# A change to a kernel

A Trainium2 kernel in raw Bass. Each change is traced through the code before it is run; then its result is given, and at the end why.

## The inputs

From the reference program:

~~~python
kernel_name = 'mk_adaln_ffn_d1_seqx_r4_6849df'
_drawn_inputs = setup_inputs
def setup_inputs(seed: int=0):
    np.random.seed(seed)
    _w = jnp.asarray
    def _rec_inputs():
        import jax
        import jax.numpy as jnp
        _rk = jax.random.key(seed)
        x = -7.109e-05 + 0.9999 * jax.random.normal(jax.random.fold_in(_rk, 1), (8, 256, 512), jnp.float32)
        _lenS = 256 - jax.random.randint(jax.random.fold_in(_rk, 7), (8,), 0, max(1, 256 // 4) + 1, jnp.int32)
        _lenS2 = 256 - jax.random.randint(jax.random.fold_in(_rk, 8), (8,), 0, max(1, 256 // 4) + 1, jnp.int32)
        itok_B_0_6 = jax.random.randint(jax.random.fold_in(_rk, 11), (8,), 0, 7, jnp.int32)
        return (x, itok_B_0_6)
    x, itok_B_0_6 = _rec_inputs()
    def _L0_cond_setup():
        import jax, jax.numpy as jnp
        import numpy as np
        B, T, D_IN, D_OUT = (16, 512, 512, 512)
        N_ADAPTERS, RANK = (8, 16)
        key = jax.random.key(seed)
        k_x, k_w, k_a, k_b, k_s, k_idx = jax.random.split(key, 6)
        x = jax.random.normal(k_x, (B, T, D_IN), dtype=jnp.float32)
        W = jax.random.normal(k_w, (D_OUT, D_IN), dtype=jnp.float32) * (1.0 / np.sqrt(D_IN))
        A = jax.random.normal(k_a, (N_ADAPTERS, RANK, D_IN), dtype=jnp.float32) * 0.02
        Bm = jax.random.normal(k_b, (N_ADAPTERS, D_OUT, RANK), dtype=jnp.float32) * 0.02
        scalings = jnp.ones((N_ADAPTERS,), dtype=jnp.float32)
        adapter_idx = jax.random.randint(k_idx, (B,), 0, N_ADAPTERS, dtype=jnp.int32)
        return {'x': x, 'W': W, 'A': A, 'Bm': Bm, 'scalings': scalings, 'adapter_idx': adapter_idx}
    _L0_cond_all = _L0_cond_setup()
    _L0_cond_in = {k: v for k, v in _L0_cond_all.items() if k in ('W', 'A', 'Bm', 'scalings')}
    del _L0_cond_all
    def _L0_ffn_setup():
        import jax, jax.numpy as jnp
        import numpy as np
        B, S, D = (4, 512, 512)
        E, K, M = (8, 2, 256)
        key = jax.random.key(seed)
        k0, k1, k2, k3, k4 = jax.random.split(key, 5)
        d_scale = D ** (-0.5)
        m_scale = M ** (-0.5)
        return {'x': jax.random.normal(k0, (B, S, D), jnp.float32), 'w_gate': jax.random.normal(k1, (D, E), jnp.float32) * d_scale, 'wi_0': jax.random.normal(k2, (E, D, M), jnp.float32) * d_scale, 'wi_1': jax.random.normal(k3, (E, D, M), jnp.float32) * d_scale, 'wo': jax.random.normal(k4, (E, M, D), jnp.float32) * m_scale}
    _L0_ffn_all = _L0_ffn_setup()
    _L0_ffn_in = {k: v for k, v in _L0_ffn_all.items() if k in ('w_gate', 'wi_0', 'wi_1', 'wo')}
    del _L0_ffn_all
    return {'x': x, 'itok_B_0_6': itok_B_0_6, 'L0_cond_W': _L0_cond_in['W'], 'L0_cond_A': _L0_cond_in['A'], 'L0_cond_Bm': _L0_cond_in['Bm'], 'L0_cond_scalings': _L0_cond_in['scalings'], 'L0_ffn_w_gate': _L0_ffn_in['w_gate'], 'L0_ffn_wi_0': _L0_ffn_in['wi_0'], 'L0_ffn_wi_1': _L0_ffn_in['wi_1'], 'L0_ffn_wo': _L0_ffn_in['wo']}
def setup_inputs(seed=0):
    import zlib
    import numpy as np
    out = dict(_drawn_inputs(seed))
    spreads = {'L0_cond_scalings': (1.0, 0.543)}
    factors = {}
    for name, (base, spread) in spreads.items():
        noise = np.random.default_rng([zlib.crc32(name.encode()), seed]).standard_normal(out[name].shape)
        drawn = base * np.exp(spread * noise) if base else spread * noise
        out[name] = jnp.asarray(drawn.astype(out[name].dtype))
    for name, factor in factors.items():
        out[name] = (out[name] * factor).astype(out[name].dtype)
    return out
~~~

## The kernel

This version passes the check below. Parts that the changes do not touch are left out, as marked.

~~~python
import numpy as np
import concourse.bass as bass
from concourse import mybir
from concourse.alu_op_type import AluOpType as ALU
F32, F32R = mybir.dt.float32, mybir.dt.float32r
BF16, I32, U32 = mybir.dt.bfloat16, mybir.dt.int32, mybir.dt.uint32
ACT = mybir.ActivationFunctionType
AX = mybir.AxisListType
P = 128
BATCHES, SEQ, D = 8, 256, 512
TOKENS = BATCHES * SEQ
KD = D // P
ADAPTERS, RANK = 8, 16
EXPERTS, TOP, M = 8, 2, 256
KM = M // P
GROUPS = 3
AROWS = GROUPS * 2 * RANK
ROWS = AROWS + 2 * EXPERTS
THIRD = 2 * RANK
PIECES = KD + KM
PAIRS = PIECES // 2
BLOCKS = TOKENS // P
ENTRIES = BLOCKS * TOP
TILES = TOP * TOKENS // P + EXPERTS - 1
VALUES = 5
Y_RING, Y_SLOTS = 3, 4
SCRATCH = 4096
WARM = 9
EARLY_TILES = YG_SLOTS = GROUP = 4
EARLY_PAIRS = 3 * PAIRS
LATE_PAIRS = {-1: (9,), 0: (10, 11), 1: (12, 13), 2: (14, 15), 3: (16, 17), 4: (18, 19), 5: (20,), 6: (21,), 7: (22,), 8: (23,)}
FIRST_TILE = [TILES - min(TILES, (min(EXPERTS - e, TOP) * TOKENS + (P - 1) * (EXPERTS - e)) // P) for e in range(EXPERTS)]
FIRST_TILE[EXPERTS - 1] = TILES - BLOCKS
FIRST_TILE[EXPERTS - 2] = TILES - 2 * BLOCKS
C_EXPERT = 0
C_THR = C_EXPERT + EXPERTS
C_TILE = C_THR + BLOCKS
C_BASE = C_TILE + 40
C_SUM = C_BASE + 40
C_BLOCK = C_SUM + BLOCKS * EXPERTS
C_ROW = C_BLOCK + ENTRIES
C_GATE = C_ROW + 1
C_ADAPTER = C_GATE + EXPERTS
C_SAME = C_ADAPTER + 1
C_IOTA = C_SAME + 2 * RANK
C_TILE2 = C_IOTA + 2 * P
C_UPPER = C_TILE2 + 2 * TILES
C_INDEX = C_UPPER + P
C_SCALING = C_INDEX + BATCHES
C_W_GATE = C_SCALING + ADAPTERS
C_EYE = C_W_GATE + KD * EXPERTS
C_ALL = C_EYE + EXPERTS
L_IDENT, L_PAD, L_ALL = 0, P, P + 40
def constants(adapter, scalings, w_gate):
# ... lines 55 to 62 left out
    c[AROWS:ROWS, C_GATE:C_GATE + EXPERTS] = np.tile(np.eye(EXPERTS), (2, 1))
# ... lines 64 to 76 left out
def build(nc, xT, x, wT, w, a_all, b_rows, b_all, experts, consts, late_consts, zeros, out):
    y_rows = nc.dram_tensor("y_rows", (TOKENS, D), F32).ap()
    start = nc.sbuf_base + (-nc.sbuf_base) % 64
    def size(shape, dt):
        n = {BF16: 2}.get(dt, 4)
        for s in shape[1:]:
            n *= s
        return n + (-n) % 32
    top = [start]
    def put(name, shape, dt, at=None):
        if at is None:
            at = top[0]
            top[0] += size(shape, dt)
        return nc.alloc_sbuf_tensor_at(name, shape, dt, offset=at)
# ... lines 91 to 100 left out
    top[0] = start + 3 * one_expert + BATCHES * 2 * KD * SEQ * 4
    xa_st = put("xa_st", [AROWS, BATCHES, SEQ], F32R)
    assert top[0] <= start + 6 * one_expert
    top[0] = start + 6 * one_expert
    w_nat = put("w_nat", [P, KD, D], F32, top[0])
# ... lines 106 to 108 left out
    b_nat = put("b_nat", [P, KD, ADAPTERS * RANK], F32)
    assert top[0] <= start + 7 * one_expert
    top[0] = start + 3 * one_expert
# ... lines 112 to 117 left out
    top[0] = start + 7 * one_expert
    wt_hi = put("wt_hi", [P, KD, D], F32R)
    wt_raw = put("wt_raw", [P, KD, D], F32, top[0])
    wt_lo = put("wt_lo", [P, KD, D], F32R)
    y_sb = put("y_sb", [P, Y_SLOTS, D], F32)
    g8 = put("g8", [EXPERTS, D + ADAPTERS * RANK], F32, top[0] - 2 * D * 4)
    assert top[0] <= end_weights
    top[0] = end_weights
    lconst = put("lconst", [P, L_ALL], F32)
    ident, pad_row = lconst[:, L_IDENT:L_IDENT + P], lconst[:, L_PAD:L_PAD + TILES]
# ... lines 128 to 135 left out
    yg = put("yg", [P, YG_SLOTS, D], F32)
    yt_hi = put("yt_hi", [P, 2, KD, P], F32R)
    yt_lo = put("yt_lo", [P, 2, KD, P], F32R)
    inter = put("inter", [P, M], F32)
# ... lines 140 to 143 left out
    top[0] = shared
# ... lines 145 to 176 left out
    place = put("place", [P, EXPERTS, BLOCKS], F32)
# ... lines 178 to 200 left out
    idx_f = put("idx_f", [P, TILES], F32, a_hl_at + 832)
    def const(c, n, rows=P):
        return sconst[0:rows, c:c + n]
    wg = const(C_W_GATE, KD * EXPERTS).rearrange("p (k e) -> p k e", k=KD)
    adapter_b = const(C_INDEX, BATCHES).bitcast(I32)
    scal_b = const(C_SCALING, ADAPTERS, AROWS)
    bank = [nc.alloc_psum_tensor(f"bank{i}", [P, 512], F32) for i in range(8)]
    ps_y = bank[0:Y_RING]
    ps_xa = [bank[3][0:ROWS, 0:SEQ], bank[4][0:ROWS, 0:SEQ]]
    ps_log = [bank[5 + i][:, 0:2 * EXPERTS].rearrange("p (j e) -> p j e", j=2) for i in range(2)]
    ps_g8 = [bank[7][0:EXPERTS], bank[6][0:EXPERTS, 256:256 + ADAPTERS * RANK]]
    ps_wg = bank[5][:, 64:64 + KD * EXPERTS]
    ps_g = bank[6][:, 64:64 + EXPERTS]
    ps_gate = bank[6][0:2 * RANK, 128:128 + BATCHES * EXPERTS]
# ... lines 215 to 218 left out
    ps_h, ps_o = [bank[3], bank[4]], [bank[5], bank[6]]
    ps_yt, ps_it = [bank[7], bank[2]], bank[1]
    S = nc.alloc_semaphore
# ... lines 222 to 228 left out
    y_stored = [S(f"y_stored{i}") for i in range(Y_SLOTS)]
# ... lines 230 to 232 left out
    added = [S("added0"), S("added1")]
    wait_carried = S("wait_carried")
    setup_done, dve_chain, scal_done = S("setup_done"), S("dve_chain"), S("scal_done")
    g8_done, g8_copied = S("g8_done"), S("g8_copied")
    gate_product, gate_copied = S("gate_product"), S("gate_copied")
    w_gate_done, w_gate_hi, w_gate_lo = S("w_gate_done"), S("w_gate_hi"), S("w_gate_lo")
    wt_hi_done, wt_lo_done = S("wt_hi_done"), S("wt_lo_done")
    x_hi_done, x_lo_done = S("x_hi_done"), S("x_lo_done")
    a_hi_done, a_lo_done, a_ready = S("a_hi_done"), S("a_lo_done"), S("a_ready")
    b_hi_done, b_lo_done = S("b_hi_done"), S("b_lo_done")
    xa_done, xl_done, xa_hi_done, xa_lo_done = S("xa_done"), S("xl_done"), S("xa_hi_done"), S("xa_lo_done")
    y_done, y_copied = S("y_done"), S("y_copied")
    logits_done, gap_done, gap_exp_done, chosen_done = S("logits_done"), S("gap_done"), S("gap_exp_done"), S("chosen_done")
    choice_done = S("choice_done")
    rank_done, onehots_done, list_done, tables_done = S("rank_done"), S("onehots_done"), S("list_done"), S("tables_done")
    ones_done, w_hi_done, w_lo_done = S("ones_done"), S("w_hi_done"), S("w_lo_done")
    t_yt, t_yt_hi, t_yt_lo = S("t_yt"), S("t_yt_hi"), S("t_yt_lo")
    t_up, t_silu, t_inter = S("t_up"), S("t_silu"), S("t_inter")
    t_it, t_it_hi, t_it_lo = S("t_it"), S("t_it_hi"), S("t_it_lo")
    t_down, t_scaled = S("t_down"), S("t_scaled")
    T0, T1 = 10, TILES - 1
    assert (T1 - T0) % 2 == 0
    def known(i):
        return isinstance(i, int)
    def ok(i):
        return not known(i) or 0 <= i < TILES
    def steps(engine, body):
        for t in range(-2, T0):
            body(t, t % 2)
        with engine.Fori(T0 // 2, (T1 + 1) // 2) as q:
            body(q * 2, 0)
            body(q * 2 + 1, 1)
        for t in range(T1, TILES + 3):
            body(t, t % 2)
    def pair(u):
        return u // PAIRS, u % PAIRS
    def late_pairs(t):
        return LATE_PAIRS.get(t, ()) if known(t) else ()
    def x_parts(b):
        return b + 2
    def hi(e, i, n=1):
        if not known(e):
            return weights[:, bass.ds(e, 1), i:i + n].rearrange("p e i n -> p (e i n)")
        return weights[:, e, i:i + n].rearrange("p i n -> p (i n)")
    def lo(e, i, n=1):
        return hi(e, PIECES + i, n)
    def loaded(e, i, n=1):
        return raw[e][:, i:i + n].rearrange("p i n -> p (i n)")
    block = nc.Block()
    with block:
        @block.sync
        def _(sp):
            def load_x(b):
                sp.dma_start(x_raw[b][:], xT[b]).then_inc(x_in[b], 16)
            def load_x0(half):
                k = slice(2 * half, 2 * half + 2)
                sp.dma_start(x_raw[0][:, k], xT[0, :, k]).then_inc(x0_in[half], 16)
            def load_wt(k):
                sp.dma_start(wt_raw[:, k], wT[k]).then_inc(wt_in[k], 16)
            def load_pair(e, i):
                sp.dma_start(loaded(e, 2 * i, 2), experts[i][e]).then_inc(pair_in[e][i], 16)
            def load_expert(e):
                for i in range(PAIRS):
                    load_pair(e, i)
            def store_y(tb):
                sp.wait_ge(y_copied, tb + 1)
                sp.dma_start(y_rows[tb * P:(tb + 1) * P, :], y_sb[:, tb % Y_SLOTS]).then_inc(y_stored[tb % Y_SLOTS], 16)
            def start_out(part):
                rows = slice(part * 2 * P, (part + 1) * 2 * P)
                sp.dma_start(out[rows, :], x[rows, :]).then_inc(out_is_x, 16)
            def fill(first, last):
                rows = slice(first * P, last * P)
                sp.dma_start(y_rows[rows, :], x[rows, :]).then_inc(y_filled, 16)
            def group_stored(g):
                for i in range(GROUP):
                    sp.wait_ge(y_stored[i], 16 * (g + 1))
                sp.sem_inc(y_groups, 1)
            load_x0(0)
# ... lines 311 to 314 left out
            load_wt(3)
            sp.dma_start(sconst[:], consts).then_inc(const_in, 16)
            sp.dma_start(w_nat[:], w).then_inc(w_nat_in, 16)
            load_x(1)
            sp.dma_start(b_nat[:], b_all).then_inc(b_nat_in, 16)
            sp.dma_start(a_raw[:], a_all).then_inc(a_in, 16)
            sp.dma_start(b_raw[:], b_rows).then_inc(b_in, 16)
# ... lines 322 to 369 left out
        def _(act):
            def split_x0(half):
                k = slice(2 * half, 2 * half + 2)
                act.wait_ge(x0_in[half], 16)
                nc.scalar.copy(x_hi[0][:, k], x_raw[0][:, k]).then_inc(x_hi_done, 1)
            def split_wt(k):
                act.wait_ge(wt_in[k], 16)
                nc.scalar.copy(wt_hi[:, k], wt_raw[:, k]).then_inc(wt_hi_done, 1)
            def split_x(b):
                act.wait_ge(x_in[b], 16)
                nc.scalar.copy(x_hi[b][:], x_raw[b][:]).then_inc(x_hi_done, 1)
            def scale_xa(b):
                act.wait_ge(xa_done, b + 1)
                if b >= 2:
                    act.wait_ge(logits_done, b - 1)
                    act.wait_ge(xa_lo_done, b - 1)
                nc.scalar.activation(xl[:, b % 2], ps_xa[b % 2], ACT.Copy, scale=scal[:, b:b + 1]).then_inc(xl_done, 1)
                nc.scalar.activation(xa_st[:, b], ps_xa[b % 2][0:AROWS], ACT.Copy, scale=scal[0:AROWS, b:b + 1]).then_inc(xa_hi_done, 1)
            def split_pair(u):
                e, i = pair(u)
                act.wait_ge(pair_in[e][i], 16)
                nc.scalar.copy(hi(e, 2 * i, 2), loaded(e, 2 * i, 2)).then_inc(w_hi_done, 1)
            def copy_y(tb):
                act.wait_ge(y_done, tb + 1)
                if tb >= Y_SLOTS:
                    act.wait_ge(y_stored[tb % Y_SLOTS], 16 * (tb // Y_SLOTS))
                nc.scalar.copy(y_sb[:, tb % Y_SLOTS], ps_y[tb % Y_RING][:]).then_inc(y_copied, 1)
            def copy_b(b):
                act.wait_ge(b_turned, b + 1)
                nc.scalar.copy(b_st[:, b], ps_b).then_inc(b_copied, 1)
            split_x0(0)
            split_wt(0)
# ... lines 402 to 405 left out
            split_x(1)
            act.wait_ge(a_in, 16)
            nc.scalar.copy(a_cat[:, :, :, 0, :], a_raw[:]).then_inc(a_hi_done, 1)
            act.wait_ge(b_in, 16)
            nc.scalar.copy(b_hl[:, 0], b_raw[:]).then_inc(b_hi_done, 1)
            act.wait_ge(g8_done, 1)
            nc.scalar.copy(g8[:, 0:D], ps_g8[0]).then_inc(g8_copied, 1)
            act.wait_ge(g8_done, 2)
            nc.scalar.copy(g8[:, D:], ps_g8[1]).then_inc(g8_copied, 1)
            split_x(2)
            act.wait_ge(w_gate_done, 1)
            for s in range(2):
                final = nc.scalar.copy(a_hl[:, s, :, AROWS:AROWS + EXPERTS], ps_wg.rearrange("p (k e) -> p k e", k=KD))
            final.then_inc(w_gate_hi, 1)
            split_x(3)
            split_x(4)
            act.wait_ge(scal_done, 1)
            scale_xa(0)
            copy_b(0)
# ... lines 425 to 447 left out
            copy_y(5)
            act.wait_ge(gap_done, 1)
            nc.scalar.activation(gap_exp[:], gap[:], ACT.Exp).then_inc(gap_exp_done, 1)
            split_pair(1)
            split_pair(2)
            for tb in range(6, BLOCKS):
                copy_y(tb)
                if tb == 6:
                    nc.scalar.activation(silu_in[:], sconst[:, 0:1], ACT.Silu)
                if tb - 3 < EARLY_PAIRS:
                    split_pair(tb - 3)
            def scale_out(t, par):
                if ok(t - 2):
                    last = known(t) and t - 2 == TILES - 1
                    act.wait_ge(t_down, t - 1)
                    if not (known(t) and t - 2 < 2):
                        act.wait_ge(added[par], (t - par) * 8)
                    i = slice(t - 2, t - 1) if known(t) else bass.ds(t - 2, 1)
                    if last:
                        nc.scalar.activation(scaled[:, par, 0:D // 2], ps_o[par][:, 0:D // 2], ACT.Copy, scale=w_tile[:, i])
                        act.wait_ge(t_down, t)
                        nc.scalar.activation(scaled[:, par, D // 2:D], ps_h[1 - par][:, D // 2:D], ACT.Copy, scale=w_tile[:, i]).then_inc(t_scaled, 1)
                    else:
                        nc.scalar.activation(scaled[:, par], ps_o[par][:], ACT.Copy, scale=w_tile[:, i]).then_inc(t_scaled, 1)
            def high_inter(t, par):
                if ok(t - 1):
                    act.wait_ge(t_it, t)
                    if not (known(t) and t - 1 < 2):
                        act.wait_ge(t_down, t - 2)
                    nc.scalar.copy(it_hi[:, (par + 1) % 2], ps_it[:, 0:M].rearrange("p (k n) -> p k n", k=KM)).then_inc(t_it_hi, 1)
            def step(t, par):
                if ok(t - 1):
                    act.wait_ge(t_up, t)
                    if not (known(t) and t - 1 < 1):
                        act.wait_ge(t_it, t - 1)
                    nc.scalar.activation(inter[:], ps_h[(par + 1) % 2][:, 0:M], ACT.Silu).then_inc(t_silu, 1)
                if ok(t + 1):
                    act.wait_ge(t_yt, t + 2)
                    if not (known(t) and t < 1):
                        act.wait_ge(t_up, t)
                    nc.scalar.copy(yt_hi[:, (par + 1) % 2], ps_yt[(par + 1) % 2][:].rearrange("p (k n) -> p k n", k=KD)).then_inc(t_yt_hi, 1)
                if known(t) and t >= TILES:
                    high_inter(t, par)
                    scale_out(t, par)
                else:
                    scale_out(t, par)
                    high_inter(t, par)
                for u in late_pairs(t):
                    split_pair(u)
            steps(act, step)
        @block.vector
        def _(dve):
            chained = [0]
            def chain(ins):
                chained[0] += 1
                ins.then_inc(dve_chain, 1)
                dve.wait_ge(dve_chain, chained[0])
            V = nc.vector
            V.memset(ones[:], 1.0).then_inc(ones_done, 1)
            V.memset(one8[:], 1.0)
            V.memset(scal[AROWS:ROWS], 1.0)
            def low(out, whole, high):
                return V.tensor_tensor(out, whole, high.bitcast(F32), ALU.subtract)
            def split_x0(half):
                k = slice(2 * half, 2 * half + 2)
                dve.wait_ge(x_hi_done, half + 1)
                low(x_lo[0][:, k], x_raw[0][:, k], x_hi[0][:, k]).then_inc(x_lo_done, 1)
            def split_wt(k):
                dve.wait_ge(wt_hi_done, k + 1)
                low(wt_lo[:, k], wt_raw[:, k], wt_hi[:, k]).then_inc(wt_lo_done, 1)
            def split_x(b):
                dve.wait_ge(x_hi_done, x_parts(b))
                low(x_lo[b][:], x_raw[b][:], x_hi[b][:]).then_inc(x_lo_done, 1)
            def split_pair(u):
                e, i = pair(u)
                dve.wait_ge(w_hi_done, u + 1)
                low(lo(e, 2 * i, 2), loaded(e, 2 * i, 2), hi(e, 2 * i, 2)).then_inc(w_lo_done, 1)
            def split_xa(b):
                dve.wait_ge(xa_hi_done, b + 1)
                rows = slice(THIRD, 2 * THIRD)
                low(xa_st[rows, b], xl[rows, b % 2], xa_st[rows, b]).then_inc(xa_lo_done, 1)
            def choose(b):
                dve.wait_ge(logits_done, b + 1)
                log = ps_log[b % 2]
                V.max(best[:, 2 * b], log[:, 0])
                chain(V.max(best[:, 2 * b + 1], log[:, 1]))
                V.max_index(best_at[:, 2 * b], best[:, 2 * b], log[:, 0])
                V.max_index(best_at[:, 2 * b + 1], best[:, 2 * b + 1], log[:, 1]).then_inc(choice_done, 1)
# ... lines 536 to 552 left out
            V.tensor_reduce(scal[0:AROWS], scal_oh[:], AX.X, ALU.add).then_inc(scal_done, 1)
            V.tensor_copy(upper[:], const(C_UPPER, P)).then_inc(setup_done, 1)
            V.tensor_copy(iota2[:], const(C_IOTA, 2 * P))
            V.tensor_copy(tile2[:], const(C_TILE2, 2 * TILES))
            shape = [P, BATCHES, 2 * RANK]
            V.tensor_scalar(select_r[:, :, 2 * THIRD:4 * THIRD], mask[:].unsqueeze(2).to_broadcast([P, BATCHES, 2 * THIRD]), 0.0, None, ALU.mult)
            for g in (0, 1, 4):
                final = V.tensor_tensor(select_r[:, :, g * THIRD:(g + 1) * THIRD], mask[:].unsqueeze(2).to_broadcast(shape),
                                        const(C_SAME, 2 * RANK).unsqueeze(1).to_broadcast(shape), ALU.mult)
            final.then_inc(b_select, 1)
            split_x(1)
            dve.wait_ge(a_hi_done, 1)
            low(a_cat[:, :, :, 1, :], a_raw[:], a_cat[:, :, :, 0, :]).then_inc(a_lo_done, 1)
            dve.wait_ge(b_hi_done, 1)
            low(b_hl[:, 1], b_raw[:], b_hl[:, 0]).then_inc(b_lo_done, 1)
            split_x(2)
            dve.wait_ge(w_gate_done, 1)
            V.tensor_copy(g_all[:], ps_g).then_inc(gate_copied, 1)
            dve.wait_ge(w_gate_hi, 1)
            for s in range(2):
                final = low(a_hl[:, s, :, AROWS + EXPERTS:ROWS], ps_wg.rearrange("p (k e) -> p k e", k=KD), a_hl[:, s, :, AROWS:AROWS + EXPERTS])
            final.then_inc(w_gate_lo, 1)
            split_x(3)
            dve.wait_ge(gate_product, 1)
            V.tensor_copy(gate[0:2 * RANK].rearrange("p b e -> p (b e)"), ps_gate).then_inc(gate_copied, 1)
            split_x(4)
            split_xa(0)
# ... lines 580 to 635 left out
            def is_slot(out, table, n, at):
                shape = [P, ENTRIES // 2, n, 2]
                return V.tensor_tensor(out, table.rearrange("p (n two) -> p n two", two=2).unsqueeze(1).to_broadcast(shape),
                                       at.rearrange("p (i two) -> p i two", two=2).unsqueeze(2).to_broadcast(shape), ALU.is_equal)
# ... lines 640 to 672 left out
            for u in range(PAIRS):
                split_pair(u)
            dve.wait_ge(list_done, 1)
            dve.wait_ge(late_in, 16)
            chain(V.tensor_copy(sums[:].rearrange("p v t -> p (v t)"), ps_list))
            V.tensor_tensor(w_tile[:], sums[:, 2], sums[:, 3], ALU.add)
# ... lines 679 to 681 left out
            chain(V.tensor_copy(idx_s[:], idx_f[:]))
            V.tensor_scalar(idx_g[:], idx_s[:], TOKENS - 1, None, ALU.bitwise_and).then_inc(tables_done, 1)
            for u in range(PAIRS, EARLY_PAIRS):
                split_pair(u)
            def step(t, par):
                if ok(t - 1):
                    dve.wait_ge(t_silu, t)
                    V.tensor_tensor(inter[:], inter[:], ps_h[(par + 1) % 2][:, M:2 * M], ALU.mult).then_inc(t_inter, 1)
                if ok(t + 1):
                    dve.wait_ge(t_yt_hi, t + 2)
                    s = (par + 1) % 2
                    low(yt_lo[:, s], ps_yt[s][:].rearrange("p (k n) -> p k n", k=KD), yt_hi[:, s]).then_inc(t_yt_lo, 1)
                if ok(t - 1):
                    dve.wait_ge(t_it_hi, t)
                    s = (par + 1) % 2
                    low(it_lo[:, s], ps_it[:, 0:M].rearrange("p (k n) -> p k n", k=KM), it_hi[:, s]).then_inc(t_it_lo, 1)
                for u in late_pairs(t):
                    split_pair(u)
            steps(dve, step)
        @block.gpsimd
        def _(pool):
            def carry_wait():
                pool.sem_inc(wait_carried, 1)
            def adapter_of(b):
                return pool.value_load(adapter_b[0:1, b:b + 1], min_val=0, max_val=ADAPTERS - 1)
            def gather_a(b):
                a = adapter_of(b)
                if b >= 2:
                    pool.wait_ge(xa_done, b - 1)
                shape = [P, KD, GROUPS, 2 * RANK]
                picked_a = a_cat[:, :, bass.ds(a, 1)].rearrange("p k a c r -> p k a (c r)").to_broadcast(shape)
                nc.gpsimd.tensor_copy(a_hl[:, b % 2, :, 0:AROWS].rearrange("p k (g c) -> p k g c", g=GROUPS), picked_a.bitcast(F32)).then_inc(a_ready, 1)
            pool.wait_ge(const_in, 16)
            pool.wait_ge(a_lo_done, 1)
            for b in range(BATCHES):
                gather_a(b)
            pool.dma_start(lconst[:], late_consts).then_inc(late_in, 16)
            for i in range(2):
                pool.dma_start(out[TOKENS + i * P:TOKENS + (i + 1) * P], zeros[i * P:(i + 1) * P]).then_inc(added[i], 16)
            pool.wait_ge(tables_done, 2)
            def gather(t):
                s = t % YG_SLOTS
                if t >= YG_SLOTS:
                    pool.wait_ge(t_yt, t - YG_SLOTS + 1)
                if t < EARLY_TILES:
                    needed = pool.value_load(need_i[0:1, t:t + 1], min_val=1, max_val=BLOCKS // GROUP)
                    pool.wait_ge(y_groups, needed)
                elif t == EARLY_TILES:
                    pool.wait_ge(y_groups, BLOCKS // GROUP)
                carry_wait()
                pool.indirect_dma_start(yg[:, s], None, y_rows, bass.IndirectOffsetOnAxis(idx_g[:, t:t + 1], 0)).then_inc(yg_in[s], 16)
            def scatter(t):
                s = t % 2
                if t >= 1:
                    before = pool.value_load(wait_i[0:1, t:t + 1], min_val=16, max_val=16 * TILES)
                pool.wait_ge(t_scaled, t + 1)
                if t == 0:
                    pool.wait_ge(out_is_x, 16 * BLOCKS // 2)
                pool.wait_ge(added[s], 16 + 16 * (t // 2))
                if t >= 1:
                    pool.wait_ge(added[1 - s], before)
                carry_wait()
                pool.indirect_dma_start(out, bass.IndirectOffsetOnAxis(idx_s[:, t:t + 1], 0), scaled[:, s], None,
                                        compute_op=ALU.add).then_inc(added[s], 16)
            for t in range(EARLY_TILES):
                gather(t)
            for t in range(1, TILES + 3):
                if EARLY_TILES <= t + 3 < TILES:
                    gather(t + 3)
                if 0 <= t - 3:
                    scatter(t - 3)
        @block.tensor
        def _(pe):
            mm = nc.tensor.matmul
            def first_product(b):
                pe.wait_ge(x_lo_done, x_parts(b))
                pe.wait_ge(a_ready, b + 1)
                if b >= 2:
                    pe.wait_ge(xa_hi_done, b - 1)
                for k in range(KD):
                    mm(ps_xa[b % 2], a_hl[:, b % 2, k], x_hi[b][:, k], start=(k == 0), stop=False)
                    final = mm(ps_xa[b % 2], a_hl[:, b % 2, k], x_lo[b][:, k], start=False, stop=(k == KD - 1))
                final.then_inc(xa_done, 1)
            def base(b, j, chunks=range(KD), passes=(0, 1, 2)):
                tb = 2 * b + j
                if b > 0 and chunks[0] == 0:
                    pe.wait_ge(x_lo_done, x_parts(b))
                    if tb >= Y_RING:
                        pe.wait_ge(y_copied, tb - Y_RING + 1)
                cols = slice(j * P, (j + 1) * P)
                for k in chunks:
                    for n in passes:
                        mm(ps_y[tb % Y_RING][:], (x_lo if n == 2 else x_hi)[b][:, k, cols], (wt_lo if n == 1 else wt_hi)[:, k],
                           start=(k == 0 and n == 0), stop=False)
            def base0_high(k):
                pe.wait_ge(x_hi_done, k // 2 + 1)
                pe.wait_ge(wt_hi_done, k + 1)
                base(0, 0, (k,), (0,))
                base(0, 1, (k,), (0,))
            def base0_low(k):
                pe.wait_ge(x_lo_done, k // 2 + 1)
                pe.wait_ge(wt_lo_done, k + 1)
                base(0, 0, (k,), (1, 2))
                base(0, 1, (k,), (1, 2))
            def turn_b(b):
                pe.wait_ge(b_lo_done, 1)
                pe.wait_ge(b_select, 1)
                if b > 0:
                    pe.wait_ge(b_copied, b)
                mm(ps_b, select_r[:, b, 0:AROWS], b_hl[:, 0], start=True, stop=False)
                mm(ps_b, select_r[:, b, 2 * THIRD:5 * THIRD], b_hl[:, 1], start=False, stop=True).then_inc(b_turned, 1)
            def delta(b):
                pe.wait_ge(xa_lo_done, b + 1)
                pe.wait_ge(b_copied, b + 1)
                for j in range(2):
                    mm(ps_y[(2 * b + j) % Y_RING][:], xa_st[:, b, j * P:(j + 1) * P], b_st[:, b], start=False, stop=True).then_inc(y_done, 1)
            def logits(b):
                pe.wait_ge(xl_done, b + 1)
                if b >= 2:
                    pe.wait_ge(choice_done, b - 1)
                for j in range(2):
                    final = mm(ps_log[b % 2][:, j], xl[:, b % 2, j * P:(j + 1) * P], gate[:, b], start=True, stop=True)
                final.then_inc(logits_done, 1)
            pe.wait_ge(ones_done, 1)
            for _ in range(WARM):
# ... lines 807 to 814 left out
            base0_low(3)
            pe.wait_ge(const_in, 16)
            pe.wait_ge(w_nat_in, 16)
            for k in range(KD):
                final = mm(ps_g8[0], wg[:, k], w_nat[:, k], start=(k == 0), stop=(k == KD - 1))
            final.then_inc(g8_done, 1)
            pe.wait_ge(b_nat_in, 16)
            for k in range(KD):
                final = mm(ps_g8[1], wg[:, k], b_nat[:, k], start=(k == 0), stop=(k == KD - 1))
            final.then_inc(g8_done, 1)
            base(1, 0, (0, 1))
            pe.wait_ge(g8_copied, 2)
            for c in range(KD):
                nc.tensor.transpose(ps_wg[:, c * EXPERTS:(c + 1) * EXPERTS], g8[:, c * P:(c + 1) * P], const(C_EYE, EXPERTS, EXPERTS))
            nc.tensor.transpose(ps_g, g8[:, D:], const(C_EYE, EXPERTS, EXPERTS)).then_inc(w_gate_done, 1)
            base(1, 0, (2, 3))
            pe.wait_ge(gate_copied, 1)
            for b in range(BATCHES):
                final = mm(ps_gate[:, b * EXPERTS:(b + 1) * EXPERTS], select[:, b], g_all[:], start=True, stop=True)
            final.then_inc(gate_product, 1)
            pe.wait_ge(w_gate_lo, 1)
            first_product(0)
# ... lines 837 to 870 left out
            mm(ps_rank, upper[:], all_chosen, start=True, stop=True)
            mm(ps_count, ones[:], all_chosen, start=True, stop=True).then_inc(rank_done, 1)
            delta(2)
            base(3, 0)
            base(3, 1)
            delta(3)
            for b in range(4, BATCHES):
                base(b, 0)
                if b == 5:
                    pe.wait_ge(onehots_done, 1)
                    for i in range(ENTRIES):
                        final = mm(ps_list, r_eq[:, i // 2, :, i % 2], q_val[:, i // 2, :, :, i % 2].rearrange("p v t -> p (v t)"), start=(i == 0), stop=(i == ENTRIES - 1))
                    final.then_inc(list_done, 1)
                base(b, 1)
                delta(b)
            def split(e):
                pe.wait_ge(w_lo_done, PAIRS * (e + 1))
            pe.wait_ge(tables_done, 1)
            pe.wait_ge(late_in, 16)
            def expert_of(t):
                return pe.value_load(expert_i[0:1, t:t + 1], min_val=0, max_val=EXPERTS - 1)
            def down_product(out, par, e, n, cols):
                k = n // 3
                left = (it_lo if n % 3 == 1 else it_hi)[:, par, k]
                right = (lo if n % 3 == 2 else hi)(e, KD + k)
                return mm(out[:, cols], left, right[:, cols], start=(n == 0), stop=(n == 3 * KM - 1))
            def down(t, par, e, products):
                for n in products:
                    final = down_product(ps_o[par], par, e, n, slice(0, D))
                if products[-1] == 3 * KM - 1:
                    final.then_inc(t_down, 1)
            def last_down(t, par, e):
                for half in range(2):
                    for n in range(3 * KM):
                        final = down_product((ps_o[par], ps_h[1 - par])[half], par, e, n, slice(half * D // 2, (half + 1) * D // 2))
                    final.then_inc(t_down, 1)
            def step(t, par):
                if ok(t):
                    for e in range(EXPERTS):
                        if FIRST_TILE[e] == t:
                            split(e)
                    e_up = expert_of(t)
                if ok(t - 2):
                    e_down = expert_of(t - 2)
                    pe.wait_ge(t_it_lo, t - 1)
                    if t - 2 >= 2:
                        pe.wait_ge(t_scaled, t - 3)
                    if t < TILES:
                        down(t, par, e_down, range(3 * KM))
                    elif t == TILES:
                        down(t, par, e_down, range(3 * KM - 1))
                    else:
                        last_down(t, par, e_down)
                if ok(t + 1):
                    s = (t + 1) % YG_SLOTS
                    pe.wait_ge(yg_in[s], 16 * ((t + 1) // YG_SLOTS + 1))
                    if t == 0:
                        pe.wait_ge(y_copied, BLOCKS - 1)
                    if t + 1 >= 2:
                        pe.wait_ge(t_yt_lo, t)
                    for k in range(KD):
                        final = nc.tensor.transpose(ps_yt[(t + 1) % 2][:, k * P:(k + 1) * P], yg[:, s, k * P:(k + 1) * P], ident)
                    final.then_inc(t_yt, 1)
                if ok(t - 1):
                    pe.wait_ge(t_inter, t)
                    if t - 1 >= 1:
                        pe.wait_ge(t_it_lo, t - 1)
                    for k in range(KM):
                        final = nc.tensor.transpose(ps_it[:, k * P:(k + 1) * P], inter[:, k * P:(k + 1) * P], ident)
                    final.then_inc(t_it, 1)
                if t == TILES:
                    down(t, par, e_down, range(3 * KM - 1, 3 * KM))
                if ok(t):
                    pe.wait_ge(t_yt_lo, t + 1)
                    if t >= 2:
                        pe.wait_ge(t_inter, t - 1)
                    for k in range(KD):
                        mm(ps_h[par][:], yt_hi[:, par, k], hi(e_up, k), start=(k == 0), stop=False)
                        mm(ps_h[par][:], yt_lo[:, par, k], hi(e_up, k), start=False, stop=False)
                        final = mm(ps_h[par][:], yt_hi[:, par, k], lo(e_up, k), start=False, stop=(k == KD - 1))
                    final.then_inc(t_up, 1)
            for t in range(-2, TILES + 3):
                step(t, t % 2)
def kernel(**inputs):
# ... lines 955 to 976 left out
    for name, v in arrays.items():
        v = np.ascontiguousarray(v)
        given[f"in_{name}"] = v
        aps[name] = nc.dram_tensor(f"in_{name}", v.shape, mybir.dt.from_np(v.dtype), kind="ExternalInput").ap()
    out = nc.dram_tensor("out_0", (TOKENS + 2 * P, D), F32, kind="ExternalOutput").ap()
# ... lines 982 to 985 left out
~~~

## The check

Each version is built for the chip and then run in the instruction-level simulator with its race detector on. The run must end, and the outputs must be finite and agree with the reference within bounds. A version can fail by a data race, a semaphore race, a deadlock, NaN or inf, wrong values, a read of memory that it has not written, or a refusal by the build. The simulator fills memory that was never written with NaN and refuses most reads of bytes that still belong to an earlier tile. The race detector takes semaphore waits and drains, with what follows from them, as order. Queue order serves between TensorE's matmuls and transposes, except in the row-tile case below; on another engine it does not order a compute instruction's write after an earlier compute instruction's read, whatever the distance. It also counts as data races, when nothing orders them, two engines on one PSUM bank and 32-partition quadrant, reads included; two matmuls from different row tiles of one tiling mode into one bank and quadrant; and two Pool instructions in which different Q7 cores both read or both write the same 16 partitions, the cores being counted from each operand's start partition. A wait on an engine's compute instruction covers its earlier compute instructions. Most reads of SBUF or PSUM bytes last written under another tensor's name are refused, padding included.

## Change 1, to the kernel above

~~~diff
--- before.py
+++ after.py
@@ -27,8 +27,9 @@
 SCRATCH = 4096
 WARM = 9
 EARLY_TILES = YG_SLOTS = GROUP = 4
-EARLY_PAIRS = 3 * PAIRS
-LATE_PAIRS = {-1: (9,), 0: (10, 11), 1: (12, 13), 2: (14, 15), 3: (16, 17), 4: (18, 19), 5: (20,), 6: (21,), 7: (22,), 8: (23,)}
+EARLY_PAIRS = 4 * PAIRS
+LATE_PAIRS = {0: (12,), 1: (13,), 2: (14, 15), 3: (16,), 4: (17,), 5: (18, 19), 6: (20,), 7: (21,), 8: (22,), 9: (23,)}
+LOW_LATER = (15, 19)
 FIRST_TILE = [TILES - min(TILES, (min(EXPERTS - e, TOP) * TOKENS + (P - 1) * (EXPERTS - e)) // P) for e in range(EXPERTS)]
 FIRST_TILE[EXPERTS - 1] = TILES - BLOCKS
 FIRST_TILE[EXPERTS - 2] = TILES - 2 * BLOCKS
@@ -120,7 +121,6 @@
     wt_raw = put("wt_raw", [P, KD, D], F32, top[0])
     wt_lo = put("wt_lo", [P, KD, D], F32R)
     y_sb = put("y_sb", [P, Y_SLOTS, D], F32)
-    g8 = put("g8", [EXPERTS, D + ADAPTERS * RANK], F32, top[0] - 2 * D * 4)
     assert top[0] <= end_weights
     top[0] = end_weights
     lconst = put("lconst", [P, L_ALL], F32)
@@ -208,7 +208,6 @@
     ps_y = bank[0:Y_RING]
     ps_xa = [bank[3][0:ROWS, 0:SEQ], bank[4][0:ROWS, 0:SEQ]]
     ps_log = [bank[5 + i][:, 0:2 * EXPERTS].rearrange("p (j e) -> p j e", j=2) for i in range(2)]
-    ps_g8 = [bank[7][0:EXPERTS], bank[6][0:EXPERTS, 256:256 + ADAPTERS * RANK]]
     ps_wg = bank[5][:, 64:64 + KD * EXPERTS]
     ps_g = bank[6][:, 64:64 + EXPERTS]
     ps_gate = bank[6][0:2 * RANK, 128:128 + BATCHES * EXPERTS]
@@ -233,7 +232,6 @@
     added = [S("added0"), S("added1")]
     wait_carried = S("wait_carried")
     setup_done, dve_chain, scal_done = S("setup_done"), S("dve_chain"), S("scal_done")
-    g8_done, g8_copied = S("g8_done"), S("g8_copied")
     gate_product, gate_copied = S("gate_product"), S("gate_copied")
     w_gate_done, w_gate_hi, w_gate_lo = S("w_gate_done"), S("w_gate_hi"), S("w_gate_lo")
     wt_hi_done, wt_lo_done = S("wt_hi_done"), S("wt_lo_done")
@@ -241,12 +239,13 @@
     a_hi_done, a_lo_done, a_ready = S("a_hi_done"), S("a_lo_done"), S("a_ready")
     b_hi_done, b_lo_done = S("b_hi_done"), S("b_lo_done")
     xa_done, xl_done, xa_hi_done, xa_lo_done = S("xa_done"), S("xl_done"), S("xa_hi_done"), S("xa_lo_done")
-    y_done, y_copied = S("y_done"), S("y_copied")
+    y_done, y_copied, last_y_copied = S("y_done"), S("y_copied"), S("last_y_copied")
     logits_done, gap_done, gap_exp_done, chosen_done = S("logits_done"), S("gap_done"), S("gap_exp_done"), S("chosen_done")
     choice_done = S("choice_done")
     rank_done, onehots_done, list_done, tables_done = S("rank_done"), S("onehots_done"), S("list_done"), S("tables_done")
     ones_done, w_hi_done, w_lo_done = S("ones_done"), S("w_hi_done"), S("w_lo_done")
     t_yt, t_yt_hi, t_yt_lo = S("t_yt"), S("t_yt_hi"), S("t_yt_lo")
+    half_yt_hi, half_yt_lo = S("half_yt_hi"), S("half_yt_lo")
     t_up, t_silu, t_inter = S("t_up"), S("t_silu"), S("t_inter")
     t_it, t_it_hi, t_it_lo = S("t_it"), S("t_it_hi"), S("t_it_lo")
     t_down, t_scaled = S("t_down"), S("t_scaled")
@@ -295,7 +294,10 @@
                 for i in range(PAIRS):
                     load_pair(e, i)
             def store_y(tb):
-                sp.wait_ge(y_copied, tb + 1)
+                if tb == BLOCKS - 1:
+                    sp.wait_ge(last_y_copied, 1)
+                else:
+                    sp.wait_ge(y_copied, tb + 1)
                 sp.dma_start(y_rows[tb * P:(tb + 1) * P, :], y_sb[:, tb % Y_SLOTS]).then_inc(y_stored[tb % Y_SLOTS], 16)
             def start_out(part):
                 rows = slice(part * 2 * P, (part + 1) * 2 * P)
@@ -408,15 +410,11 @@
             nc.scalar.copy(a_cat[:, :, :, 0, :], a_raw[:]).then_inc(a_hi_done, 1)
             act.wait_ge(b_in, 16)
             nc.scalar.copy(b_hl[:, 0], b_raw[:]).then_inc(b_hi_done, 1)
-            act.wait_ge(g8_done, 1)
-            nc.scalar.copy(g8[:, 0:D], ps_g8[0]).then_inc(g8_copied, 1)
-            act.wait_ge(g8_done, 2)
-            nc.scalar.copy(g8[:, D:], ps_g8[1]).then_inc(g8_copied, 1)
-            split_x(2)
             act.wait_ge(w_gate_done, 1)
             for s in range(2):
                 final = nc.scalar.copy(a_hl[:, s, :, AROWS:AROWS + EXPERTS], ps_wg.rearrange("p (k e) -> p k e", k=KD))
             final.then_inc(w_gate_hi, 1)
+            split_x(2)
             split_x(3)
             split_x(4)
             act.wait_ge(scal_done, 1)
@@ -450,12 +448,15 @@
             nc.scalar.activation(gap_exp[:], gap[:], ACT.Exp).then_inc(gap_exp_done, 1)
             split_pair(1)
             split_pair(2)
-            for tb in range(6, BLOCKS):
+            for tb in range(6, BLOCKS - 1):
                 copy_y(tb)
                 if tb == 6:
                     nc.scalar.activation(silu_in[:], sconst[:, 0:1], ACT.Silu)
-                if tb - 3 < EARLY_PAIRS:
+                if tb - 3 < 3 * PAIRS:
                     split_pair(tb - 3)
+                if tb == 13:
+                    for u in range(3 * PAIRS, EARLY_PAIRS):
+                        split_pair(u)
             def scale_out(t, par):
                 if ok(t - 2):
                     last = known(t) and t - 2 == TILES - 1
@@ -485,7 +486,13 @@
                     act.wait_ge(t_yt, t + 2)
                     if not (known(t) and t < 1):
                         act.wait_ge(t_up, t)
-                    nc.scalar.copy(yt_hi[:, (par + 1) % 2], ps_yt[(par + 1) % 2][:].rearrange("p (k n) -> p k n", k=KD)).then_inc(t_yt_hi, 1)
+                    k = slice(0, KD)
+                    whole = ps_yt[(par + 1) % 2][:].rearrange("p (k n) -> p k n", k=KD)
+                    if known(t) and t == -1:
+                        nc.scalar.copy(yt_hi[:, 0, 0:KD // 2], whole[:, 0:KD // 2]).then_inc(half_yt_hi, 1)
+                        k = slice(KD // 2, KD)
+                        whole = ps_h[1][:].rearrange("p (k n) -> p k n", k=KD)
+                    nc.scalar.copy(yt_hi[:, (par + 1) % 2, k], whole[:, k]).then_inc(t_yt_hi, 1)
                 if known(t) and t >= TILES:
                     high_inter(t, par)
                     scale_out(t, par)
@@ -565,13 +572,13 @@
             low(a_cat[:, :, :, 1, :], a_raw[:], a_cat[:, :, :, 0, :]).then_inc(a_lo_done, 1)
             dve.wait_ge(b_hi_done, 1)
             low(b_hl[:, 1], b_raw[:], b_hl[:, 0]).then_inc(b_lo_done, 1)
-            split_x(2)
             dve.wait_ge(w_gate_done, 1)
             V.tensor_copy(g_all[:], ps_g).then_inc(gate_copied, 1)
             dve.wait_ge(w_gate_hi, 1)
             for s in range(2):
                 final = low(a_hl[:, s, :, AROWS + EXPERTS:ROWS], ps_wg.rearrange("p (k e) -> p k e", k=KD), a_hl[:, s, :, AROWS:AROWS + EXPERTS])
             final.then_inc(w_gate_lo, 1)
+            split_x(2)
             split_x(3)
             dve.wait_ge(gate_product, 1)
             V.tensor_copy(gate[0:2 * RANK].rearrange("p b e -> p (b e)"), ps_gate).then_inc(gate_copied, 1)
@@ -683,20 +690,34 @@
             V.tensor_scalar(idx_g[:], idx_s[:], TOKENS - 1, None, ALU.bitwise_and).then_inc(tables_done, 1)
             for u in range(PAIRS, EARLY_PAIRS):
                 split_pair(u)
+            dve.wait_ge(y_done, BLOCKS)
+            dve.wait_ge(y_stored[(BLOCKS - 1) % Y_SLOTS], 16 * ((BLOCKS - 1) // Y_SLOTS))
+            V.tensor_copy(y_sb[:, (BLOCKS - 1) % Y_SLOTS], ps_y[(BLOCKS - 1) % Y_RING][:]).then_inc(last_y_copied, 1)
             def step(t, par):
                 if ok(t - 1):
                     dve.wait_ge(t_silu, t)
                     V.tensor_tensor(inter[:], inter[:], ps_h[(par + 1) % 2][:, M:2 * M], ALU.mult).then_inc(t_inter, 1)
+                for u in late_pairs(t - 1):
+                    if u in LOW_LATER:
+                        split_pair(u)
                 if ok(t + 1):
+                    s = (par + 1) % 2
+                    k = slice(0, KD)
+                    whole = ps_yt[s][:].rearrange("p (k n) -> p k n", k=KD)
+                    if known(t) and t == -1:
+                        dve.wait_ge(half_yt_hi, 1)
+                        low(yt_lo[:, 0, 0:KD // 2], whole[:, 0:KD // 2], yt_hi[:, 0, 0:KD // 2]).then_inc(half_yt_lo, 1)
+                        k = slice(KD // 2, KD)
+                        whole = ps_h[1][:].rearrange("p (k n) -> p k n", k=KD)
                     dve.wait_ge(t_yt_hi, t + 2)
-                    s = (par + 1) % 2
-                    low(yt_lo[:, s], ps_yt[s][:].rearrange("p (k n) -> p k n", k=KD), yt_hi[:, s]).then_inc(t_yt_lo, 1)
+                    low(yt_lo[:, s, k], whole[:, k], yt_hi[:, s, k]).then_inc(t_yt_lo, 1)
                 if ok(t - 1):
                     dve.wait_ge(t_it_hi, t)
                     s = (par + 1) % 2
                     low(it_lo[:, s], ps_it[:, 0:M].rearrange("p (k n) -> p k n", k=KM), it_hi[:, s]).then_inc(t_it_lo, 1)
                 for u in late_pairs(t):
-                    split_pair(u)
+                    if u not in LOW_LATER:
+                        split_pair(u)
             steps(dve, step)
         @block.gpsimd
         def _(pool):
@@ -730,26 +751,29 @@
                     pool.wait_ge(y_groups, BLOCKS // GROUP)
                 carry_wait()
                 pool.indirect_dma_start(yg[:, s], None, y_rows, bass.IndirectOffsetOnAxis(idx_g[:, t:t + 1], 0)).then_inc(yg_in[s], 16)
-            def scatter(t):
+            def others(t):
+                return pool.value_load(wait_i[0:1, t:t + 1], min_val=16, max_val=16 * TILES)
+            def scatter(t, before):
                 s = t % 2
-                if t >= 1:
-                    before = pool.value_load(wait_i[0:1, t:t + 1], min_val=16, max_val=16 * TILES)
-                pool.wait_ge(t_scaled, t + 1)
                 if t == 0:
                     pool.wait_ge(out_is_x, 16 * BLOCKS // 2)
                 pool.wait_ge(added[s], 16 + 16 * (t // 2))
                 if t >= 1:
                     pool.wait_ge(added[1 - s], before)
+                pool.wait_ge(t_scaled, t + 1)
                 carry_wait()
                 pool.indirect_dma_start(out, bass.IndirectOffsetOnAxis(idx_s[:, t:t + 1], 0), scaled[:, s], None,
                                         compute_op=ALU.add).then_inc(added[s], 16)
             for t in range(EARLY_TILES):
                 gather(t)
-            for t in range(1, TILES + 3):
-                if EARLY_TILES <= t + 3 < TILES:
+            for t in range(1, TILES):
+                if t + 3 < TILES:
                     gather(t + 3)
                 if 0 <= t - 3:
-                    scatter(t - 3)
+                    scatter(t - 3, others(t - 3) if t > 3 else None)
+            waits = [others(t) for t in range(TILES - 3, TILES)]
+            for t in range(TILES - 3, TILES):
+                scatter(t, waits[t - TILES + 3])
         @block.tensor
         def _(pe):
             mm = nc.tensor.matmul
@@ -815,19 +839,14 @@
             base0_low(3)
             pe.wait_ge(const_in, 16)
             pe.wait_ge(w_nat_in, 16)
-            for k in range(KD):
-                final = mm(ps_g8[0], wg[:, k], w_nat[:, k], start=(k == 0), stop=(k == KD - 1))
-            final.then_inc(g8_done, 1)
+            for c in range(KD):
+                for k in range(KD):
+                    mm(ps_wg[:, c * EXPERTS:(c + 1) * EXPERTS], w_nat[:, k, c * P:(c + 1) * P], wg[:, k], start=(k == 0), stop=(k == KD - 1))
             pe.wait_ge(b_nat_in, 16)
             for k in range(KD):
-                final = mm(ps_g8[1], wg[:, k], b_nat[:, k], start=(k == 0), stop=(k == KD - 1))
-            final.then_inc(g8_done, 1)
-            base(1, 0, (0, 1))
-            pe.wait_ge(g8_copied, 2)
-            for c in range(KD):
-                nc.tensor.transpose(ps_wg[:, c * EXPERTS:(c + 1) * EXPERTS], g8[:, c * P:(c + 1) * P], const(C_EYE, EXPERTS, EXPERTS))
-            nc.tensor.transpose(ps_g, g8[:, D:], const(C_EYE, EXPERTS, EXPERTS)).then_inc(w_gate_done, 1)
-            base(1, 0, (2, 3))
+                final = mm(ps_g, b_nat[:, k], wg[:, k], start=(k == 0), stop=(k == KD - 1))
+            final.then_inc(w_gate_done, 1)
+            base(1, 0)
             pe.wait_ge(gate_copied, 1)
             for b in range(BATCHES):
                 final = mm(ps_gate[:, b * EXPERTS:(b + 1) * EXPERTS], select[:, b], g_all[:], start=True, stop=True)
@@ -889,36 +908,47 @@
             pe.wait_ge(late_in, 16)
             def expert_of(t):
                 return pe.value_load(expert_i[0:1, t:t + 1], min_val=0, max_val=EXPERTS - 1)
-            def down_product(out, par, e, n, cols):
+            def down_product(out, par, e, n, cols, first, last):
                 k = n // 3
                 left = (it_lo if n % 3 == 1 else it_hi)[:, par, k]
                 right = (lo if n % 3 == 2 else hi)(e, KD + k)
-                return mm(out[:, cols], left, right[:, cols], start=(n == 0), stop=(n == 3 * KM - 1))
+                return mm(out[:, cols], left, right[:, cols], start=first, stop=last)
             def down(t, par, e, products):
                 for n in products:
-                    final = down_product(ps_o[par], par, e, n, slice(0, D))
+                    final = down_product(ps_o[par], par, e, n, slice(0, D), n == 0, n == 3 * KM - 1)
                 if products[-1] == 3 * KM - 1:
                     final.then_inc(t_down, 1)
             def last_down(t, par, e):
+                order = [n for n in range(3 * KM) if n % 3 != 1] + [n for n in range(3 * KM) if n % 3 == 1]
                 for half in range(2):
-                    for n in range(3 * KM):
-                        final = down_product((ps_o[par], ps_h[1 - par])[half], par, e, n, slice(half * D // 2, (half + 1) * D // 2))
+                    for n in order:
+                        if n == 1:
+                            pe.wait_ge(t_it_lo, t - 1)
+                        final = down_product((ps_o[par], ps_h[1 - par])[half], par, e, n, slice(half * D // 2, (half + 1) * D // 2),
+                                             n == order[0], n == order[-1])
                     final.then_inc(t_down, 1)
+            def turn_inter(t):
+                pe.wait_ge(t_inter, t)
+                if t - 1 >= 1:
+                    pe.wait_ge(t_it_lo, t - 1)
+                for k in range(KM):
+                    final = nc.tensor.transpose(ps_it[:, k * P:(k + 1) * P], inter[:, k * P:(k + 1) * P], ident)
+                final.then_inc(t_it, 1)
             def step(t, par):
                 if ok(t):
-                    for e in range(EXPERTS):
-                        if FIRST_TILE[e] == t:
-                            split(e)
                     e_up = expert_of(t)
                 if ok(t - 2):
                     e_down = expert_of(t - 2)
-                    pe.wait_ge(t_it_lo, t - 1)
+                    if t - 2 == TILES - 1:
+                        pe.wait_ge(t_it_hi, t - 1)
+                    else:
+                        pe.wait_ge(t_it_lo, t - 1)
                     if t - 2 >= 2:
                         pe.wait_ge(t_scaled, t - 3)
                     if t < TILES:
                         down(t, par, e_down, range(3 * KM))
                     elif t == TILES:
-                        down(t, par, e_down, range(3 * KM - 1))
+                        down(t, par, e_down, range(4))
                     else:
                         last_down(t, par, e_down)
                 if ok(t + 1):
@@ -929,22 +959,28 @@
                     if t + 1 >= 2:
                         pe.wait_ge(t_yt_lo, t)
                     for k in range(KD):
-                        final = nc.tensor.transpose(ps_yt[(t + 1) % 2][:, k * P:(k + 1) * P], yg[:, s, k * P:(k + 1) * P], ident)
+                        place = ps_h[1] if t == -1 and k >= KD // 2 else ps_yt[(t + 1) % 2]
+                        final = nc.tensor.transpose(place[:, k * P:(k + 1) * P], yg[:, s, k * P:(k + 1) * P], ident)
                     final.then_inc(t_yt, 1)
-                if ok(t - 1):
-                    pe.wait_ge(t_inter, t)
-                    if t - 1 >= 1:
-                        pe.wait_ge(t_it_lo, t - 1)
-                    for k in range(KM):
-                        final = nc.tensor.transpose(ps_it[:, k * P:(k + 1) * P], inter[:, k * P:(k + 1) * P], ident)
-                    final.then_inc(t_it, 1)
+                if ok(t - 1) and t != 1:
+                    turn_inter(t)
                 if t == TILES:
-                    down(t, par, e_down, range(3 * KM - 1, 3 * KM))
+                    down(t, par, e_down, range(4, 3 * KM))
                 if ok(t):
-                    pe.wait_ge(t_yt_lo, t + 1)
+                    for e in range(EXPERTS):
+                        if FIRST_TILE[e] == t:
+                            split(e)
+                    if t == 0:
+                        pe.wait_ge(half_yt_lo, 1)
+                    else:
+                        pe.wait_ge(t_yt_lo, t + 1)
                     if t >= 2:
                         pe.wait_ge(t_inter, t - 1)
                     for k in range(KD):
+                        if t == 0 and k == KD // 2:
+                            pe.wait_ge(t_yt_lo, 1)
+                        if t == 1 and k == 1:
+                            turn_inter(t)
                         mm(ps_h[par][:], yt_hi[:, par, k], hi(e_up, k), start=(k == 0), stop=False)
                         mm(ps_h[par][:], yt_lo[:, par, k], hi(e_up, k), start=False, stop=False)
                         final = mm(ps_h[par][:], yt_hi[:, par, k], lo(e_up, k), start=False, stop=(k == KD - 1))
~~~

### Trace

1. Hunks in order.
- Constants: EARLY_PAIRS 9→12, new LATE_PAIRS, LOW_LATER (15, 19).
- `g8`, `ps_g8`, `g8_done`, `g8_copied` go; `last_y_copied`, `half_yt_hi`, `half_yt_lo` arrive.
- SP: `store_y(15)` waits on `last_y_copied`.
- ACT: g8 copies removed, `split_x(2)` moved after the gate copy; y copies stop at tb 14; pairs 9..11 split after tb 13; tile 0's yt_hi in two halves, the second from `ps_h[1]` (bank 4).
- DVE: `split_x(2)` moved, block 15 copied by DVE, LOW_LATER pairs deferred, yt_lo in halves.
- Pool: scatter waits reordered, tail waits preloaded.
- PE: gate product computed directly into `ps_wg`/`ps_g` (banks 5, 6), last down product reordered, `turn_inter`, `split` moved, half waits at t=0.

2. Gate product. Formerly wg.T @ w_nat gave [8, 512], then chunks were transposed to [128, 8]. Now `w_nat[:, k, c*P:(c+1)*P]` is stationary [128,128] and `wg[:, k]` moving [128, 8], so the output is the same [128, 8] chunk c. Same for `b_nat[:, k]`, 128 columns. All operands are F32. Do four groups in bank 5 spoil each other? Each start clears the bank's bits but not data, and groups run one after another, so earlier chunks stay. The Trainium skill's PSUM page says exactly that: bits only are cleared.

3. Waits lost with g8. `g8_copied` ordered the reads of g8 and, before PE's later writes in banks 6 and 7, ACT's reads of `ps_g8`; both are gone. `w_nat_in`, `b_nat_in`, `const_in` remain before the matmuls. `w_gate_done` is on the last matmul, and covers the earlier ones. `ps_gate` in bank 6 is written after `gate_copied >= 1`, when DVE has read `ps_g`. ACT reads bank 5 while DVE reads bank 6; DVE touches bank 5 only after `w_gate_hi`.

4. Can the moved split_x(2) hang anything? PE reaches `w_gate_done` after base0 and DMAs only; `base(1, 0)` needs `x_lo_done >= 3`, which is x0 twice and x1, split before the gate section on both engines. `x_hi_done` order stays x1, x2, x3. No cycle.

5. Early pairs 9..11. ACT order: 1, 2, then tb 6..11 gives 3..8, tb 13 gives 9..11, then 12 upward; `w_hi_done >= u+1` keeps its meaning. Expert 3's bytes: one expert is 12·512·4 = 24576 B, x is 65536 B from 3 experts on, so expert 3 lies on the first 24 KiB of the x area. At that point ACT has passed `y_done >= 14`, so base and delta through batch 6 are over. With x batch by batch that is batches 0..2; with highs first, batches 0..5. Both are finished; the placement lines are left out.

6. Could ACT waiting on `pair_in[3]` before `copy_y(14)` stop SP? That needs SP to queue expert 3 behind `store_y(14)`. SP's order is left out, so nothing printed shows it. This stays a residual risk.

7. Block 15. DVE waits `y_done` 16 and `y_stored[3] >= 48` (blocks 3, 7, 11), then copies bank 0 (15 % 3) to slot 3. ACT copies 0..14, so `y_copied` ends at 15; PE's printed waits ask for at most BLOCKS-1 = 15, and base asks 13. SP stores after `last_y_copied`. Bank 0 has no tile-phase use in the printed lists (3,4 / 5,6 / 7,2 / 1). DVE's splits before it need `w_hi_done` 12, which does not depend on block 15 in printed lines.

8. Tile 0 at t=-1. PE transposes k 0,1 into bank 7 and k 2,3 into bank 4, columns 256:512. Is bank 4 free? `ps_xa[1]` is last read by ACT for b=7: `xa_hi_done` 8 → DVE → `xa_lo_done` 8 → `delta(7)` on PE. `tables_done` has also reached 2, for which Pool waits before the gather that raises `yg_in`, so list results have been read. Other hidden banks are not shown, but `ps_b` is covered by `b_copied` 8.
ACT reads bank 7, increments `half_yt_hi`, then reads bank 4 columns 256:512 through `whole[:, 2:4]`. DVE reads bank 7 only after `half_yt_hi` and bank 4 only after `t_yt_hi` 1. No shared bank at one time.

9. PE t=0: transposes of tile 1 into bank 2 after `y_copied` 15 (block 14 was there). Up products in bank 3: k 0,1 after `half_yt_lo`, k 2 after `t_yt_lo >= 1`; the highs follow through DVE's own waits. At t=1 bank 4 is restarted after `t_yt_lo >= 2`, when both bank 4 readers are done. Tile 2's transposes into bank 7 wait `t_yt_lo >= 1`.

10. `turn_inter(1)` inside the k loop: waits `t_inter` 1, which needs `t_up` 1 from t=0 only. It writes bank 1 with the bank 4 group open, so bits of that group survive. Block 13's read of bank 1 is covered by `y_copied` 15. The local `place` in step shadows an SBUF name only within step, so it does no harm.

11. Pair order on DVE: t=2: 14; t=3: 15, 16; t=4: 17; t=5: 18; t=6: 19, 20; t=7..9: 21..23. Ascending, so `w_lo_done` counts hold. In the Fori `late_pairs(t-1)` gets a non-int and returns (). TILES = 39; FIRST_TILE is 0,1,2,3,4,5,7,23. At t=5 PE needs 18: pair 17 closes DVE step 4, which needs only PE work through step 4. At t=7 it needs 21: pair 20 closes step 6. No cycle.

12. Pool: loop t 1..38 gathers 4..38 and scatters 0..35; the tail does 36..38. Every old wait still precedes each DMA, and `before` is loaded after `tables_done` 2. Same set, same counts.

13. End. t=39: `range(4)` and `range(4, 6)` with start at n=0, stop and `t_down` at n=5. t=40: order 0,2,3,5,1,4; highs need `t_it_hi` 39, and n=1 waits `t_it_lo` 39. ACT reads bank 5 at `t_down` 39 while PE writes bank 4, then bank 4 at 40. Bank 4's tile 37 readers ended before `t_inter` 38; bank 5's by `t_scaled` 37.

14. No fault follows from the printed lines. The riskiest new access is the transpose of tile 0 into bank 4, closed ahead by `pe.wait_ge(xa_lo_done, b + 1)` in delta and afterwards by `pe.wait_ge(t_yt_lo, t + 1)`. What remains is SP's unseen load order for expert 3. A pass is forecast.

Verdict before the run: it passes the check (chance of passing: 85 in 100).

### Result

The version passed the check. It also gave the right result on a Trainium2 chip.

## Why change 1 passed

A near version failed with a data race:

~~~text
PsumBankConflict: PSUM bank conflict (core 0): DVE READ(bank7) and the earlier Activation READ(bank7) both use PSUM bank 7, partitions 0-31, and nothing orders them: the earlier instruction is Activation instruction #72 and engine DVE is only synchronized with Activation instructions through #71.
Prior Instruction I-438 : ACT TensorCopy out=[dt.float32r@yt_hi_106_set+256:[[1024, 128], [1, 256]]] in=[dt.float32@bank7_set+256:[[512, 128], [1, 256]]]  update:S[t_yt_hi]++1
[cut]
~~~

From that version to this one:

~~~diff
--- before.py
+++ after.py
@@ -492,4 +492,5 @@
                         nc.scalar.copy(yt_hi[:, 0, 0:KD // 2], whole[:, 0:KD // 2]).then_inc(half_yt_hi, 1)
                         k = slice(KD // 2, KD)
+                        whole = ps_h[1][:].rearrange("p (k n) -> p k n", k=KD)
                     nc.scalar.copy(yt_hi[:, (par + 1) % 2, k], whole[:, k]).then_inc(t_yt_hi, 1)
                 if known(t) and t >= TILES:
@@ -708,4 +709,5 @@
                         low(yt_lo[:, 0, 0:KD // 2], whole[:, 0:KD // 2], yt_hi[:, 0, 0:KD // 2]).then_inc(half_yt_lo, 1)
                         k = slice(KD // 2, KD)
+                        whole = ps_h[1][:].rearrange("p (k n) -> p k n", k=KD)
                     dve.wait_ge(t_yt_hi, t + 2)
                     low(yt_lo[:, s, k], whole[:, k], yt_hi[:, s, k]).then_inc(t_yt_lo, 1)
@@ -958,5 +960,6 @@
                         pe.wait_ge(t_yt_lo, t)
                     for k in range(KD):
-                        final = nc.tensor.transpose(ps_yt[(t + 1) % 2][:, k * P:(k + 1) * P], yg[:, s, k * P:(k + 1) * P], ident)
+                        place = ps_h[1] if t == -1 and k >= KD // 2 else ps_yt[(t + 1) % 2]
+                        final = nc.tensor.transpose(place[:, k * P:(k + 1) * P], yg[:, s, k * P:(k + 1) * P], ident)
                     final.then_inc(t_yt, 1)
                 if ok(t - 1) and t != 1:
~~~

The riskiest spot is tile 0's turn at t = -1. ACT copies the first half of `whole`, raises `half_yt_hi`, and goes straight on to copy the second half, while DVE, released by `dve.wait_ge(half_yt_hi, 1)`, reads the first half. In the near version both halves sat in `ps_yt[0]`, bank 7. The message names ACT's `TensorCopy` from `bank7_set+256`, the second half that updates `t_yt_hi`, against a DVE read of bank 7 synchronized only through Activation #71. The DVE read is likely the `low` of the first half.

The rule, stated by the message and by the Trainium skill's PSUM page, is that two engines may not access one bank and quadrant unordered, reads included and disjoint columns included. The line that keeps this version right is `place = ps_h[1] if t == -1 and k >= KD // 2 else ps_yt[(t + 1) % 2]`, together with the two `whole = ps_h[1][:]...` lines: ACT's second read moves to bank 4 while DVE reads bank 7. DVE reads bank 4 only after `dve.wait_ge(t_yt_hi, t + 2)`, that is 1, when ACT's second copy is done. Before the change the single whole-tile copy and that same wait separated the engines.

The trace in hindsight. The forecast was right, and step 8 decided it: ACT on bank 7 then bank 4, DVE on bank 7 only after `half_yt_hi` and on bank 4 only after `t_yt_hi` 1. Steps 5 and 6 rested on left-out lines: the placement of expert 3 over the x area and SP's load order. The pass settles in the simulator that neither races nor deadlocks, and the chip run gave the right result.

To carry over. When a PSUM copy is split so that a second engine can start on the first half early, check that the first engine's remaining half lies in another bank or another quadrant; disjoint columns of one bank and quadrant still conflict when nothing orders them, even between two reads.
